# A change to a kernel

A Trainium2 kernel in Tile. Each change is traced through the code before it is run; then its result is given, and at the end why.

## The kernel

This version passes the check below.

~~~python
from contextlib import ExitStack
import concourse.bass as bass
import concourse.tile as tile
from concourse import mybir
from concourse._compat import with_exitstack
from concourse.ap import dram_disjoint_views
from concourse.masks import make_identity, make_upper_triangular
F32 = mybir.dt.float32
BF16 = mybir.dt.bfloat16
I32 = mybir.dt.int32
AF = mybir.ActivationFunctionType
ALU = mybir.AluOpType
AX = mybir.AxisListType
PSUM = bass.MemoryType.PSUM
DRAM = bass.MemoryType.DRAM
P = 128
CH = 512
LN_EPS = 1e-5
NORM_EPS_SQ = 1e-24
LOWEST = -3.0e38
@with_exitstack
def scan_moe_kernel(
    ctx: ExitStack,
    tc: tile.TileContext,
    x: bass.AP,
    choosers: bass.AP,
    prompt_wT: bass.AP,
    x_proj_wT: bass.AP,
    dt_wT: bass.AP,
    dt_bias: bass.AP,
    a_logs: bass.AP,
    ds_: bass.AP,
    w_up: bass.AP,
    w_down: bass.AP,
    out: bass.AP,
):
    nc = tc.nc
    B, L, D = x.shape
    E = w_up.shape[0]
    K = choosers.shape[2] - E
    NS = prompt_wT.shape[1]
    R = dt_wT.shape[0]
    H = w_down.shape[2] * P // D
    J = L // P
    ND = D // P
    NH = H // P
    NCH = L // CH
    JC = CH // P
    XP = R + 2 * NS
    TS = P
    NT = (2 * B * L - E) // TS + E
    SH = 4
    BJ = B * J
    assert K == E == 8 and R == 32 and L % CH == 0 and H == CH
    NQ = 4
    Q = NS // NQ
    G = P // Q
    assert Q * G == P and G == 32
    cst = ctx.enter_context(tc.tile_pool(name="cst", bufs=1))
    lst = ctx.enter_context(tc.tile_pool(name="lst", bufs=4))
    pre = ctx.enter_context(tc.tile_pool(name="pre", bufs=4))
    prep = ctx.enter_context(tc.tile_pool(name="prep", bufs=2))
    scn = ctx.enter_context(tc.tile_pool(name="scn", bufs=2))
    ffn = ctx.enter_context(tc.tile_pool(name="ffn", bufs=2))
    ps_s = ctx.enter_context(tc.tile_pool(name="ps_s", bufs=1, space=PSUM))
    ps_t = ctx.enter_context(tc.tile_pool(name="ps_t", bufs=2, space=PSUM))
    ps_h = ctx.enter_context(tc.tile_pool(name="ps_h", bufs=1, space=PSUM))
    ps_m = ctx.enter_context(tc.tile_pool(name="ps_m", bufs=2, space=PSUM))
    front = ctx.enter_context(ExitStack())
    tok = front.enter_context(tc.tile_pool(name="tok", bufs=8))
    sml = front.enter_context(tc.tile_pool(name="sml", bufs=1))
    dram = ctx.enter_context(tc.tile_pool(name="dram", bufs=1, space=DRAM))
    w_row = cst.tile([P, NT], I32, name="w_row")
    line_of = [cst.tile([P, J], I32, name=f"line_of{b}") for b in range(B)]
    token_of = cst.tile([P, NT], I32, name="token_of")
    first = [cst.tile([K, NCH], F32, name=f"first{b}") for b in range(B)]
    ROWS = B * L + TS
    xn_d = dram.tile([ROWS, D + SH], F32, name="xn")
    acc_d = dram.tile([ROWS, D], F32, name="acc")
    bc_d = [
        [dram.tile([2 * NS, CH], F32, name=f"bc{b}_{c}") for c in range(NCH)] for b in range(B)
    ]
    traced = nc.cur_bb.bb.instructions
    start_of_order = len(traced)
    KE = K + E
    chosen_by = cst.tile([P, ND, KE], F32, name="chosen_by")
    nc.sync.dma_start(chosen_by, choosers)
    assert KE <= G
    x_rows = [x[b].rearrange("(p j) d -> p j d", j=J) for b in range(B)]
    def load_x(b: int, j0: int, pool=tok):
        xt = pool.tile([P, JC, D + SH], F32, tag="tok", name="xt")
        nc.sync.dma_start(xt[:, :, 0:D], x_rows[b][:, j0 : j0 + JC, :])
        return xt
    xts = [load_x(b, j0) for b in range(B) for j0 in range(0, J, JC)]
    ident = cst.tile([P, P], F32, name="ident")
    make_identity(nc, ident)
    for xt in xts:
        nc.gpsimd.memset(xt[:, :, D:], 0.0)
    before = cst.tile([P, P], F32, name="before")
    make_upper_triangular(nc, before, val=1.0, diag=False)
    ones = cst.tile([P, P], F32, name="ones")
    nc.vector.memset(ones, 1.0)
    mask = cst.tile([P, G], F32, name="mask")
    nc.vector.tensor_reduce(mask, ident.rearrange("p (t n) -> p t n", n=Q), AX.X, ALU.add)
    idx_l = sml.tile([P, BJ, K], F32, name="idx_l")
    nc.gpsimd.iota(
        idx_l, pattern=[[0, BJ], [1, K]], base=-K, channel_multiplier=0,
        allow_small_or_imprecise_dtypes=True,
    )
    BK = B * K
    idx_m = sml.tile([P, BK, J], F32, name="idx_m")
    nc.gpsimd.iota(
        idx_m.rearrange("p (b k) j -> p b k j", b=B), pattern=[[0, B], [1, K], [0, J]], base=-K,
        channel_multiplier=0, allow_small_or_imprecise_dtypes=True,
    )
    keep = sml.tile([P, BK, J], F32, name="keep")
    nc.vector.memset(keep, 1.0)
    nc.vector.memset(keep[:, :, 0:1], 0.0)
    keep2 = sml.tile([P, E, BJ], F32, name="keep2")
    nc.vector.memset(keep2, 1.0)
    nc.vector.memset(keep2[:, :, 0:1], 0.0)
    idx_t = cst.tile([P, NT], F32, name="idx_t")
    nc.gpsimd.iota(
        idx_t, pattern=[[1, NT]], base=0, channel_multiplier=0,
        allow_small_or_imprecise_dtypes=True,
    )
    LC = 8
    idx_p = cst.tile([P, P, LC], BF16, name="idx_p")
    nc.gpsimd.iota(
        idx_p, pattern=[[1, P], [0, LC]], base=0, channel_multiplier=0,
        allow_small_or_imprecise_dtypes=True,
    )
    part_p = cst.tile([P, B], F32, name="part_p")
    nc.gpsimd.iota(
        part_p, pattern=[[P, B]], base=0, channel_multiplier=1, allow_small_or_imprecise_dtypes=True
    )
    part_j = cst.tile([P, J], BF16, name="part_j")
    nc.gpsimd.iota(
        part_j, pattern=[[1, J]], base=1, channel_multiplier=0, allow_small_or_imprecise_dtypes=True
    )
    spare = cst.tile([P, 1], F32, name="spare")
    nc.gpsimd.iota(
        spare, pattern=[[0, 1]], base=B * L + 1, channel_multiplier=1,
        allow_small_or_imprecise_dtypes=True,
    )
    zero = cst.tile([P, D + SH], F32, name="zero")
    nc.vector.memset(zero, 0.0)
    te8 = cst.tile([P, NT], F32, name="te8")
    row_p = cst.tile([P, 1], F32, name="row_p")
    nc.gpsimd.iota(
        row_p, pattern=[[0, 1]], base=0, channel_multiplier=1, allow_small_or_imprecise_dtypes=True
    )
    NW = 3
    w13_sb = [cst.tile([P, 2 * ND * H], F32, name=f"w13_{i}") for i in range(NW - 1)]
    w2_sb = [cst.tile([P, NH * D], F32, name=f"w2_{i}") for i in range(NW - 1)]
    at = cst.tile([K, CH], F32, name="at")
    nc.gpsimd.iota(
        at, pattern=[[1, CH]], base=0, channel_multiplier=0, allow_small_or_imprecise_dtypes=True
    )
    begins = cst.tile([K, NCH], F32, name="begins")
    nc.gpsimd.iota(
        begins, pattern=[[-CH, NCH]], base=0, channel_multiplier=0,
        allow_small_or_imprecise_dtypes=True,
    )
    pwT = cst.tile([P, ND, NS], F32, name="pwT")
    nc.sync.dma_start(pwT, prompt_wT.rearrange("(h p) s -> p h s", p=P))
    xpT = cst.tile([P, ND, XP], F32, name="xpT")
    nc.sync.dma_start(xpT, x_proj_wT.rearrange("(h p) c -> p h c", p=P))
    dtT = cst.tile([R, D], F32, name="dtT")
    nc.sync.dma_start(dtT, dt_wT)
    bias = cst.tile([P, ND], F32, name="bias")
    nc.sync.dma_start(bias, dt_bias)
    dcol = cst.tile([P, ND], F32, name="dcol")
    nc.sync.dma_start(dcol, ds_)
    na = cst.tile([P, ND, NS], F32, name="na")
    nc.sync.dma_start(na, a_logs)
    nc.sync.dma_start(xn_d[B * L :, :], zero)
    nc.sync.dma_start(acc_d[B * L :, :], zero[:, 0:D])
    def rsqrt(r, v, shape):
        guess = sml.tile(shape, I32, tag="rs_g", name="rs_g")
        nc.vector.tensor_scalar(guess, v[:].bitcast(I32), 1, None, ALU.logical_shift_right)
        nc.vector.tensor_scalar(
            r[:].bitcast(I32), guess, -1.0, float(0x5F3759DF), ALU.mult, ALU.add
        )
        t = sml.tile(shape, F32, tag="rs_t", name="rs_t")
        for _ in range(3):
            nc.vector.scalar_tensor_tensor(t, v, -0.5, r, ALU.mult, ALU.mult)
            nc.vector.tensor_mul(t, t, r)
            nc.vector.scalar_tensor_tensor(r, t, 1.5, r, ALU.add, ALU.mult)
    sq = sml.tile([P, ND, K], F32, tag="sq_m", name="sq_m")
    nc.vector.tensor_mul(sq, chosen_by[:, :, 0:K], chosen_by[:, :, 0:K])
    pk = ps_m.tile([P, KE + K], F32, tag="m", name="pk")
    for h in range(ND):
        nc.tensor.matmul(pk[:, 0:KE], lhsT=ones, rhs=chosen_by[:, h, :], start=h == 0, stop=h == ND - 1)
    for h in range(ND):
        nc.tensor.matmul(pk[:, KE:], lhsT=ones, rhs=sq[:, h, :], start=h == 0, stop=h == ND - 1)
    chooser = cst.tile([P, ND, G], F32, name="chooser")
    nc.vector.memset(chooser, 0.0)
    nc.vector.scalar_tensor_tensor(
        chooser[:, :, 0:KE], pk[:, 0:KE].unsqueeze(1).to_broadcast([P, ND, KE]), -1.0 / D, chosen_by, ALU.mult,
        ALU.add,
    )
    m_len = sml.tile([P, K], F32, tag="m_len", name="m_len")
    nc.vector.tensor_scalar_max(m_len, pk[:, KE:], NORM_EPS_SQ)
    m_scale = sml.tile([P, K], F32, tag="m_scale", name="m_scale")
    rsqrt(m_scale, m_len, [P, K])
    def small_weights():
        diag = cst.tile([P, ND, P], F32, name="diag")
        for h in range(ND):
            nc.vector.tensor_scalar(diag[:, h, :], ident, dcol[:, h : h + 1], None, ALU.mult)
        cp = cst.tile([K, XP], F32, name="cp")
        nc.vector.memset(cp, 0.0)
        differ = cst.tile([P, ND, K], F32, name="differ")
        nc.vector.tensor_copy(differ[:, :, 0:1], chosen_by[:, :, 0:1])
        nc.vector.tensor_sub(differ[:, :, 1:], chosen_by[:, :, 1:K], chosen_by[:, :, 0 : K - 1])
        pc = ps_m.tile([K, NS], F32, tag="m", name="pc")
        for h in range(ND):
            nc.tensor.matmul(
                pc, lhsT=differ[:, h, :], rhs=pwT[:, h, :], start=h == 0, stop=h == ND - 1
            )
        nc.vector.tensor_copy(cp[:, R + NS :], pc)
        nc.scalar.activation(na, na, AF.Exp)
        nc.vector.tensor_scalar_mul(na, na, -1.0)
        return diag, cp
    def over(v, last_dim):
        return v.unsqueeze(2).to_broadcast([P, v.shape[1], last_dim])
    def first_of_max(v, m, i):
        n = v.shape[1]
        nc.vector.tensor_reduce(m, v, AX.X, ALU.max)
        c = sml.tile([P, n, K], F32, tag="fm_c", name="fm_c", bufs=2)
        nc.vector.tensor_tensor(c, v, over(m, K), ALU.is_equal)
        nc.vector.tensor_mul(c, c, idx_l[:, 0:n, :])
        nc.vector.tensor_reduce(i, c, AX.X, ALU.min)
    def list_tokens(place, of_batch, width: int, tag: str, factors, between=()):
        n = place.shape[1]
        lo_hi = []
        for what, op, by in (("lo", ALU.bitwise_and, P - 1), ("hi", ALU.logical_shift_right, 7)):
            v = lst.tile([P, n], I32, tag=f"{tag}i", name="v", bufs=1)
            nc.vector.tensor_scalar(v, place, by, None, op)
            f = lst.tile([P, n], BF16, tag=f"{tag}{what}", name="f", bufs=1)
            nc.vector.tensor_copy(f, v)
            lo_hi.append(f)
        lo, hi = lo_hi
        pl = ps_m.tile([P, 2, width], F32, tag="m", name="pl")
        for m in range(n // LC):
            own = slice(m * LC, (m + 1) * LC)
            one, num = factors(width)
            nc.vector.tensor_tensor(
                one, idx_p, lo[:, own].unsqueeze(1).to_broadcast([P, P, LC]), ALU.is_equal
            )
            nc.vector.tensor_tensor(
                num[:, 2], idx_p[:, 0:width, :], hi[:, own].unsqueeze(1).to_broadcast([P, width, LC]),
                ALU.is_equal,
            )
            b = of_batch[m]
            j0 = m * LC % J
            nc.scalar.activation(num[:, 0], num[:, 2], AF.Copy, scale=part_p[:, b : b + 1])
            nc.vector.tensor_mul(
                num[:, 1], num[:, 2],
                part_j[:, j0 : j0 + LC].unsqueeze(1).to_broadcast([P, width, LC]),
            )
            for i in range(LC):
                nc.tensor.matmul(
                    pl, lhsT=one[:, :, i], rhs=num[:, 0:2, :, i],
                    start=m == 0 and i == 0, stop=m == n // LC - 1 and i == LC - 1,
                )
            if m < len(between):
                between[m]()
        by_p = lst.tile([P, width], F32, tag=f"{tag}h", name="by_p", bufs=1)
        nc.vector.tensor_scalar_mul(by_p, pl[:, 0, :], float(J))
        tokens = lst.tile([P, width], F32, tag=f"{tag}t", name="tokens", bufs=1)
        nc.vector.tensor_add(tokens, by_p, pl[:, 1, :])
        return tokens
    def front_factors(width: int):
        one = tok.tile([P, P, LC], BF16, tag="tok", name="one")
        num = tok.tile([P, 3, width, LC], BF16, tag="tok", name="num")
        return one, num
    def late_factors(width: int):
        one = lst.tile([P, P, LC], BF16, tag="one", name="one", bufs=1)
        num = lst.tile([P, 3, width, LC], BF16, tag="num", name="num", bufs=1)
        return one, num
    by_chooser = [ps_h.tile([P, CH], F32, tag=f"h{b}", name="by_chooser") for b in range(B)]
    scores = [ps_s.tile([P, JC, JC, G], F32, tag=f"y{b}", name="scores") for b in range(B)]
    st = sml.tile([P, BJ, 6], F32, tag="st", name="st")
    xTs = {}
    def take_stats(k: int):
        for i in range(JC):
            nc.vector.bn_stats(st[:, k * JC + i, :], xts[k][:, i, 0:D])
    def turn_rows(k: int):
        xTs[k] = prep.tile([P, ND, CH], F32, tag="du" if k % 2 else "dl", name="xT")
        for h in range(ND):
            pool, tag = ((ps_m, "m"), (ps_t, "t"))[h]
            pt = pool.tile([P, JC, P], F32, tag=tag, name="pt_x")
            for i in range(JC):
                nc.tensor.transpose(pt[:, i, :], xts[k][:, i, h * P : (h + 1) * P], ident)
            nc.scalar.copy(xTs[k][:, h, :], pt.rearrange("p i t -> p (i t)"))
    def score(ks):
        for h in range(ND):
            for k in ks:
                b, r0 = k * JC // J, k % (J // JC) * G
                nc.tensor.matmul(
                    by_chooser[b][r0 : r0 + G, :], lhsT=chooser[:, h, :], rhs=xTs[k][:, h, :],
                    start=h == 0, stop=h == ND - 1,
                )
    def turn_scores(b: int):
        scT = scn.tile([P, CH], F32, tag="ht", name="scT", bufs=4)
        nc.scalar.copy(scT, by_chooser[b])
        for i in range(JC):
            nc.tensor.transpose(scores[b][:, :, i, :], scT[:, i * P : (i + 1) * P], ident)
    def of_batch(b: int):
        return scores[b].rearrange("p a i c -> p (a i) c")
    def find_norm():
        nm = sml.tile([P, BJ], F32, tag="nm", name="nm")
        nc.vector.tensor_add(nm, st[:, :, 1], st[:, :, 4])
        nc.vector.tensor_scalar_mul(nm, nm, -0.5)
        df = sml.tile([P, BJ], F32, tag="df", name="df")
        nc.vector.tensor_sub(df, st[:, :, 1], st[:, :, 4])
        nc.vector.tensor_mul(df, df, df)
        ve = sml.tile([P, BJ], F32, tag="ve", name="ve")
        nc.vector.tensor_add(ve, st[:, :, 2], st[:, :, 5])
        nc.vector.scalar_tensor_tensor(df, df, D / 4.0, ve, ALU.mult, ALU.add)
        nc.vector.tensor_scalar(ve, df, 1.0 / D, LN_EPS, ALU.mult, ALU.add)
        rstd = sml.tile([P, BJ], F32, tag="rstd", name="rstd")
        rsqrt(rstd, ve, [P, BJ])
        nr = sml.tile([P, BJ], F32, tag="nr", name="nr")
        nc.vector.tensor_mul(nr, nm, rstd)
        return nm, rstd, nr
    def normalize(k: int, on_act: bool):
        for i in range(JC):
            j = k * JC + i
            row = xts[k][:, i, 0:D]
            if on_act:
                nc.scalar.activation(
                    row, row, AF.Identity, bias=nr[:, j : j + 1], scale=rstd[:, j : j + 1]
                )
            else:
                nc.vector.tensor_scalar(
                    row, row, nm[:, j : j + 1], rstd[:, j : j + 1], ALU.add, ALU.mult
                )
        b, j0 = k * JC // J, k * JC % J
        nc.sync.dma_start(
            xn_d[b * L : (b + 1) * L, :].rearrange("(p j) d -> p j d", j=J)[:, j0 : j0 + JC, :],
            xts[k],
        )
    def sort_tokens():
        sc = sml.tile([P, BJ, K], F32, tag="sc", name="sc")
        for b in range(B):
            nc.vector.tensor_tensor(
                sc[:, b * J : (b + 1) * J, :], of_batch(b)[:, :, 0:K],
                m_scale.unsqueeze(1).to_broadcast([P, J, K]), ALU.mult,
            )
        bm = sml.tile([P, BJ], F32, tag="bm", name="bm")
        bk = sml.tile([P, BJ], F32, tag="bk", name="bk")
        first_of_max(sc, bm, bk)
        oh = sml.tile([P, BK, J], F32, tag="both", name="oh")
        nc.vector.tensor_tensor(
            oh.rearrange("p (b k) j -> p b k j", b=B), idx_m.rearrange("p (b k) j -> p b k j", b=B),
            bk.rearrange("p (b j) -> p b j", b=B).unsqueeze(2).to_broadcast([P, B, K, J]),
            ALU.is_equal,
        )
        cum = sml.tile([P, BK, J], F32, tag="cum2", name="cum")
        nc.vector.tensor_tensor_scan(
            cum.rearrange("p k j -> p (k j)"), keep.rearrange("p k j -> p (k j)"),
            oh.rearrange("p k j -> p (k j)"), 0.0, ALU.mult, ALU.add,
        )
        tot = sml.tile([P, BK], F32, tag="tot", name="tot")
        nc.vector.tensor_copy(tot, cum[:, :, J - 1])
        pn = ps_m.tile([P, 2 * BK + B], F32, tag="m", name="pn")
        nc.tensor.matmul(pn[:, 0:BK], lhsT=before, rhs=tot, start=True, stop=True)
        nc.tensor.matmul(pn[:, BK : 2 * BK], lhsT=ones, rhs=tot, start=True, stop=True)
        for b in range(B):
            nc.tensor.matmul(
                pn[0:K, 2 * BK + b : 2 * BK + b + 1], lhsT=tot[:, b * K : (b + 1) * K],
                rhs=ones[:, 0:1], start=True, stop=True,
            )
        cnt = sml.tile([P, BK], F32, tag="cnt", name="cnt")
        nc.vector.tensor_copy(cnt, pn[:, BK : 2 * BK])
        base = sml.tile([P, BK], F32, tag="base", name="base")
        for b in range(B):
            own = slice(b * K, (b + 1) * K)
            nc.vector.tensor_tensor_scan(
                base[:, own], ones[:, 0:K], cnt[:, own], 0.0, ALU.mult, ALU.add
            )
        nc.vector.tensor_sub(base, base, cnt)
        nc.vector.scalar_tensor_tensor(base, base, -1.0, pn[:, 0:BK], ALU.add, ALU.add)
        cntT = sml.tile([K, B], F32, tag="cntT", name="cntT")
        nc.vector.tensor_copy(cntT, pn[0:K, 2 * BK : 2 * BK + B])
        po = ps_m.tile([K, B], F32, tag="m", name="po")
        nc.tensor.matmul(po, lhsT=before[0:K, 0:K], rhs=cntT, start=True, stop=True)
        fst = sml.tile([K, B], F32, tag="fst", name="fst")
        nc.vector.tensor_copy(fst, po)
        nc.vector.tensor_tensor(cum, cum, over(base, J), ALU.add)
        nc.vector.tensor_mul(cum, cum, oh)
        posf = sml.tile([P, BJ], F32, tag="posf", name="posf")
        nc.vector.tensor_reduce(
            posf.rearrange("p (b j) -> p b j", b=B),
            cum.rearrange("p (b k) j -> p b j k", b=B), AX.X, ALU.add,
        )
        pos = cst.tile([P, BJ], I32, name="pos")
        nc.vector.tensor_copy(pos, posf)
        for b in range(B):
            nc.vector.tensor_scalar(first[b], begins, fst[:, b : b + 1], None, ALU.add)
        return pos
    def list_rows(b: int, pos):
        own = slice(b * J, (b + 1) * J)
        tokens = list_tokens(
            pos[:, own], [b] * (J // LC), J, "s", late_factors
        )
        nc.vector.tensor_scalar(line_of[b], tokens, -1.0, None, ALU.add)
    lg = sml.tile([P, BJ, E], F32, tag="lg", name="lg")
    oh_e = sml.tile([P, 2, BJ, E], F32, tag="oh", name="oh_e")
    best = [sml.tile([P, BJ], F32, tag=f"best{i}", name="best") for i in range(2)]
    which = [sml.tile([P, BJ], F32, tag=f"which{i}", name="which") for i in range(2)]
    both = sml.tile([P, E, BJ], F32, tag="both", name="both")
    def choose(b: int):
        own = slice(b * J, (b + 1) * J)
        for i in range(2):
            first_of_max(
                lg[:, own, :] if i else of_batch(b)[:, :, K:KE], best[i][:, own], which[i][:, own]
            )
            nc.vector.tensor_tensor(
                oh_e[:, i, own, :], idx_l[:, own, :], over(which[i][:, own], E), ALU.is_equal
            )
            if i == 0:
                nc.vector.scalar_tensor_tensor(
                    lg[:, own, :], oh_e[:, 0, own, :], LOWEST, of_batch(b)[:, :, K:KE], ALU.mult,
                    ALU.add,
                )
        nc.vector.tensor_add(
            both[:, :, own].rearrange("p e j -> p j e"), oh_e[:, 0, own, :], oh_e[:, 1, own, :]
        )
    def route():
        oh = oh_e
        (m1, m2), (i1, i2) = best, which
        (m1, m2), (i1, i2) = best, which
        cum = sml.tile([P, E, BJ], F32, tag="cum2", name="cum2")
        nc.vector.tensor_tensor_scan(
            cum.rearrange("p e j -> p (e j)"), keep2.rearrange("p e j -> p (e j)"),
            both.rearrange("p e j -> p (e j)"), 0.0, ALU.mult, ALU.add,
        )
        tot = sml.tile([P, E], F32, tag="tot2", name="tot2")
        nc.vector.tensor_copy(tot, cum[:, :, BJ - 1])
        pn = ps_m.tile([P, 2 * E], F32, tag="m", name="pn2")
        nc.tensor.matmul(pn[:, 0:E], lhsT=before, rhs=tot, start=True, stop=True)
        nc.tensor.matmul(pn[:, E:], lhsT=ones, rhs=tot, start=True, stop=True)
        normalize(n_x - 1, False)
        n_i = sml.tile([P, E], I32, tag="n_i", name="n_i")
        nc.vector.tensor_scalar(n_i, pn[:, E:], float(TS - 1), None, ALU.add)
        nc.vector.tensor_scalar(
            n_i, n_i, TS.bit_length() - 1, None, ALU.logical_shift_right
        )
        nt = sml.tile([P, E], F32, tag="nt", name="nt")
        nc.vector.tensor_copy(nt, n_i)
        end = sml.tile([P, E], F32, tag="end", name="end")
        nc.vector.tensor_tensor_scan(end, ones[:, 0:E], nt, 0.0, ALU.mult, ALU.add)
        base = sml.tile([P, E], F32, tag="base2", name="base2")
        nc.vector.tensor_sub(base, end, nt)
        nc.vector.tensor_scalar(base, base, float(TS), -1.0, ALU.mult, ALU.add)
        nc.vector.tensor_add(base, base, pn[:, 0:E])
        nc.vector.tensor_tensor(cum, cum, over(base, BJ), ALU.add)
        at = sml.tile([P, 2, BJ, E], F32, tag="at", name="at_slot")
        for i in range(2):
            nc.vector.tensor_mul(at[:, i], oh[:, i], cum.rearrange("p e j -> p j e"))
        sf = sml.tile([P, 2, BJ], F32, tag="sf", name="sf")
        nc.vector.tensor_reduce(sf, at, AX.X, ALU.add)
        slot = sml.tile([P, 2 * BJ], I32, tag="slot", name="slot")
        nc.vector.tensor_copy(slot, sf.rearrange("p i j -> p (i j)"))
        def find_weights():
            ge = sml.tile([P, NT, E], F32, tag="ge", name="ge")
            nc.vector.tensor_tensor(
                ge, over(idx_t, E), end.unsqueeze(1).to_broadcast([P, NT, E]), ALU.is_ge
            )
            te = sml.tile([P, NT], F32, tag="te", name="te")
            nc.vector.tensor_reduce(te, ge, AX.X, ALU.add)
            nc.vector.tensor_scalar_min(te, te, float(E - 1))
            nc.vector.tensor_scalar(te8, te, -float(E), None, ALU.add)
            held = sml.tile([P, NT], F32, tag="held", name="held")
            nc.vector.memset(held[:, 0:NW], 0.0)
            nc.vector.tensor_tensor(held[:, NW:], te[:, NW:], te[:, : NT - NW], ALU.is_equal)
            nc.vector.tensor_scalar(held, held, float(E * P), row_p, ALU.mult, ALU.add)
            nc.vector.scalar_tensor_tensor(w_row, te, float(P), held, ALU.mult, ALU.add)
            for t in tiles[: NW - 1]:
                t.load_up()
                t.load_down()
        def find_shares():
            share = sml.tile([P, BJ, SH], F32, tag="share", name="share")
            nc.vector.tensor_copy(share[:, :, 0], i1)
            nc.vector.tensor_copy(share[:, :, 3], i2)
            nc.vector.tensor_sub(m2, m2, m1)
            nc.vector.tensor_mul(m2, m2, rstd)
            nc.scalar.activation(m2, m2, AF.Exp)
            nc.vector.tensor_scalar_add(m1, m2, 1.0)
            nc.vector.reciprocal(m1, m1)
            nc.vector.tensor_mul(share[:, :, 1], m2, m1)
            nc.vector.tensor_sub(share[:, :, 2], m1, share[:, :, 1])
            for b in range(B):
                nc.sync.dma_start(
                    xn_d[b * L : (b + 1) * L, D:].rearrange("(p j) c -> p j c", j=J),
                    share[:, b * J : (b + 1) * J, :],
                )
        tokens = list_tokens(
            slot, [m * LC // J % B for m in range(2 * BJ // LC)], NT, "e", front_factors,
            [lambda: None, find_weights, lambda: None, find_shares],
        )
        none = sml.tile([P, NT], F32, tag="none", name="none")
        nc.vector.tensor_scalar(none, tokens, 0.0, spare, ALU.is_equal, ALU.mult)
        nc.vector.scalar_tensor_tensor(token_of, tokens, -1.0, none, ALU.add, ALU.add)
    def gather_scan(b: int, c: int):
        xs = pre.tile([P, JC, D + SH], F32, tag="tok", name="xs")
        for i in range(JC):
            q = c * JC + i
            nc.gpsimd.indirect_dma_start(
                out=xs[:, i, :], out_offset=None, in_=xn_d,
                in_offset=bass.IndirectOffsetOnAxis(ap=line_of[b][:, q : q + 1], axis=0),
            )
        return xs
    class Piece:
        def __init__(self, b: int, c: int):
            self.b, self.c = b, c
            self.zs, self.ys, self.bts = [None] * NQ, [None] * ND, [None] * NQ
        def gather(self):
            self.xs = gather_scan(self.b, self.c)
        def turn(self, h: int):
            if h == 0:
                self.u = pre.tile([P, ND, CH], F32, tag="tok", name="u")
            pt = ps_m.tile([P, JC, P], F32, tag="m", name="pt_u")
            for i in range(JC):
                nc.tensor.transpose(pt[:, i, :], self.xs[:, i, h * P : (h + 1) * P], ident)
            nc.scalar.copy(self.u[:, h, :], pt.rearrange("p i t -> p (i t)"))
        def find_members(self):
            b, c = self.b, self.c
            self.member = scn.tile([K, CH], F32, tag="member", name="member", bufs=1)
            nc.vector.tensor_scalar(self.member, at, first[b][:, c : c + 1], None, ALU.is_ge)
        def project(self, h: int):
            if h == 0:
                self.px = ps_m.tile([XP, CH], F32, tag="m", name="px")
            nc.tensor.matmul(
                self.px, lhsT=xpT[:, h, :], rhs=self.u[:, h, :], start=h == 0, stop=False
            )
        def end_projection(self):
            nc.tensor.matmul(self.px, lhsT=cp, rhs=self.member, start=False, stop=True)
            self.xd = prep.tile([XP, CH], F32, tag="xd", name="xd")
            nc.scalar.copy(self.xd, self.px)
            nc.sync.dma_start(bc_d[self.b][self.c], self.xd[R:XP, :])
        def load_z(self, q: int):
            z = scn.tile([P, CH // G, G], F32, tag=f"z{q}", name="z", bufs=1)
            rows = bc_d[self.b][self.c][NS + q * Q : NS + (q + 1) * Q, :]
            nc.sync.dma_start(
                z.rearrange("p a t -> p (a t)"),
                rows.unsqueeze(0).to_broadcast([G, Q, CH]),
            )
            self.zs[q] = z
        def mask_z(self, q: int):
            z = self.zs[q]
            nc.vector.tensor_mul(z, z, mask.unsqueeze(1).to_broadcast([P, CH // G, G]))
        def load_b(self, q: int):
            bt = scn.tile([P, Q, CH], F32, tag="b", name="bt")
            nc.sync.dma_start(
                bt, bc_d[self.b][self.c][q * Q : (q + 1) * Q, :].partition_broadcast(P)
            )
            self.bts[q] = bt
        def step_size(self, h: int):
            if h == 0:
                self.e = pre.tile([P, ND, CH], F32, tag="tok", name="e")
                self.r = pre.tile([P, ND, CH], F32, tag="tok", name="r")
            pd = ps_m.tile([P, CH], F32, tag="m", name="pd")
            nc.tensor.matmul(
                pd, lhsT=dtT[:, h * P : (h + 1) * P], rhs=self.xd[0:R, :], start=True, stop=True
            )
            nc.scalar.activation(self.e[:, h, :], pd, AF.Abs, bias=bias[:, h : h + 1])
            nc.scalar.activation(self.r[:, h, :], pd, AF.Relu, bias=bias[:, h : h + 1])
        def decay_of_one(self, h: int):
            if h == 0:
                self.w = scn.tile([P, ND, CH], F32, tag="w", name="w", bufs=1)
            nc.scalar.activation(self.e[:, h, :], self.e[:, h, :], AF.Exp, scale=-1.0)
            nc.scalar.activation(self.w[:, h, :], self.e[:, h, :], AF.Identity, bias=ones[:, 0:1])
        def log(self):
            self.dl = prep.tile([P, ND, CH], F32, tag="dl", name="dl")
            nc.scalar.activation(self.dl, self.w, AF.Ln)
        def series(self, i: int):
            if i == 0:
                nc.vector.scalar_tensor_tensor(
                    self.e, self.w, 1.0, self.e, ALU.subtract, ALU.subtract
                )
            elif i == 1:
                nc.vector.tensor_sub(self.r, self.r, self.e)
            elif i == 2:
                nc.vector.tensor_add(self.dl, self.dl, self.r)
            else:
                self.du = prep.tile([P, ND, CH], F32, tag="du", name="du")
                nc.vector.tensor_mul(self.du, self.dl, self.u)
        def begin(self, h: int):
            y = ps_s.tile([P, JC, P], F32, tag=f"y{h}", name=f"y{h}")
            for i in range(JC):
                nc.tensor.matmul(
                    y[:, i, :], lhsT=self.u[:, h, i * P : (i + 1) * P], rhs=diag[:, h, :],
                    start=i == 0, stop=False, skip_group_check=True,
                )
            self.ys[h] = y
        def take_sums(self, h: int):
            if h == 0:
                self.yt = late.tile([P, JC, D], F32, tag="yt", name="yt", bufs=2)
            nc.scalar.copy(self.yt[:, :, h * P : (h + 1) * P], self.ys[h])
        def add_sums(self, to):
            add_rows(
                to,
                [
                    (line_of[self.b][:, self.c * JC + i : self.c * JC + i + 1], self.yt[:, i, :])
                    for i in range(JC)
                ],
            )
    carry = cst.tile([P, NQ, ND, Q], F32, name="carry")
    class Step:
        def __init__(self, piece: Piece, q: int, h: int):
            self.piece, self.q, self.h = piece, q, h
            self.da, self.bu, self.ht = [None] * Q, [None] * Q, [None] * JC
        def decay(self, i: int):
            n = self.q * Q + i
            self.da[i] = scn.tile([P, CH], F32, tag="da", name="da", bufs=6)
            nc.scalar.activation(
                self.da[i], self.piece.dl[:, self.h, :], AF.Exp, scale=na[:, self.h, n : n + 1]
            )
        def feed(self, i: int):
            self.bu[i] = scn.tile([P, CH], F32, tag="bu", name="bu", bufs=3)
            nc.vector.tensor_mul(
                self.bu[i], self.piece.du[:, self.h, :], self.piece.bts[self.q][:, i, :]
            )
        def scan(self, i: int):
            p, q, h = self.piece, self.q, self.h
            if i == 0:
                self.hs = late.tile([P, CH, Q], F32, tag="hs", name="hs", bufs=3)
            start = carry[:, q, h, i : i + 1] if p.c else 0.0
            nc.vector.tensor_tensor_scan(
                self.hs[:, :, i], self.da[i], self.bu[i], start, ALU.mult, ALU.add
            )
        def keep_last(self):
            if self.piece.c < NCH - 1:
                nc.scalar.copy(carry[:, self.q, self.h, :], self.hs[:, CH - 1, :])
        def turn(self, i: int):
            pt = ps_t.tile([P, P // G, P], F32, tag="t", name="pt_s")
            for j in range(P // G):
                t0 = i * P + j * G
                nc.tensor.transpose(
                    pt[:, j, :], self.hs[:, t0 : t0 + G, :].rearrange("p t n -> p (t n)"), ident
                )
            self.ht[i] = scn.tile([P, P // G, P], F32, tag="ht", name="ht", bufs=4)
            nc.scalar.copy(self.ht[i], pt)
        def contract(self, i: int):
            p, q = self.piece, self.q
            for j in range(P // G):
                nc.tensor.matmul(
                    p.ys[self.h][j * G : (j + 1) * G, i, :],
                    lhsT=p.zs[q][:, i * (P // G) + j, :], rhs=self.ht[i][:, j, :],
                    start=False, stop=q == NQ - 1, skip_group_check=True,
                )
    out_rows = out.rearrange("b l d -> (b l) d")
    after = mybir.DependencyInfo(mybir.DependencyClass.Sync, mybir.DependencyReason.DATA)
    behind = mybir.DependencyInfo(mybir.DependencyClass.NoSync, mybir.DependencyReason.DATA)
    adding = []
    def wait_for_adds(ins):
        for other in adding:
            tc.add_manual_dep(ins, other.name, after, reason="rows added")
    def add_rows(to, parts):
        now = []
        for numbers, rows in parts:
            ins = nc.gpsimd.indirect_dma_start(
                out=to, out_offset=bass.IndirectOffsetOnAxis(ap=numbers, axis=0),
                in_=rows, in_offset=None, compute_op=ALU.add,
            ).ins
            for other in now:
                tc.declare_no_dep(ins, other, reason="different rows")
            wait_for_adds(ins)
            now.append(ins)
        adding[:] = now
    up_rows = w_up.rearrange("e p c -> (e p) c")
    down_rows = w_down.rearrange("e p c -> (e p) c")
    class Tile:
        def __init__(self, t: int):
            self.t = t
        def fetch(self, to, rows):
            nc.gpsimd.indirect_dma_start(
                out=to[self.t % NW], out_offset=None, in_=rows,
                in_offset=bass.IndirectOffsetOnAxis(ap=w_row[:, self.t : self.t + 1], axis=0),
                bounds_check=E * P - 1, oob_is_err=False,
            )
        def load_up(self):
            self.fetch(w13_sb, up_rows)
        def load_down(self):
            self.fetch(w2_sb, down_rows)
        def load_rows(self):
            self.xg = ffn.tile([P, D + SH], F32, tag="xg", name="xg_sb", bufs=4)
            nc.gpsimd.indirect_dma_start(
                out=self.xg, out_offset=None, in_=xn_d,
                in_offset=bass.IndirectOffsetOnAxis(ap=token_of[:, self.t : self.t + 1], axis=0),
            )
        def turn(self):
            xg = self.xg
            pt = ps_m.tile([P, ND, P], F32, tag="m", name="pt_g")
            for h in range(ND):
                nc.tensor.transpose(pt[:, h, :], xg[:, h * P : (h + 1) * P], ident)
            self.xT = ffn.tile([P, ND, TS], F32, tag="xT", name="xT")
            nc.scalar.copy(self.xT, pt)
            self.own = ffn.tile([P, 1], F32, tag="own", name="own", bufs=6)
            nc.vector.scalar_tensor_tensor(
                self.own, xg[:, D : D + 1], te8[:, self.t : self.t + 1], xg[:, D + 2 : D + 3],
                ALU.is_equal, ALU.mult,
            )
        def up(self, i: int):
            wk = w13_sb[self.t % NW][:, i * ND * H : (i + 1) * ND * H].rearrange(
                "p (h f) -> p h f", h=ND
            )
            p = ps_h.tile([P, NH, TS], F32, tag=f"h{i}", name=f"p{i}_ps")
            for f in range(NH):
                for h in range(ND):
                    nc.tensor.matmul(
                        p[:, f, :], lhsT=wk[:, h, f * P : (f + 1) * P], rhs=self.xT[:, h, :],
                        start=h == 0, stop=h == ND - 1,
                    )
            if i == 0:
                self.p1 = p
                self.s = ffn.tile([P, NH, TS], F32, tag="t", name="t_sb")
                nc.scalar.activation(self.s, p, AF.Tanh, scale=0.5)
            else:
                self.p3 = p
        def silu(self):
            nc.vector.scalar_tensor_tensor(self.s, self.s, 1.0, self.p1, ALU.add, ALU.mult)
        def gate(self):
            self.g = ffn.tile([P, NH, TS], F32, tag="g", name="g")
            nc.vector.scalar_tensor_tensor(self.g, self.s, 0.5, self.p3, ALU.mult, ALU.mult)
        def down(self):
            w2 = w2_sb[self.t % NW].rearrange("p (f d) -> p f d", f=NH)
            py = ps_m.tile([P, D], F32, tag="m", name="py")
            for f in range(NH):
                nc.tensor.matmul(
                    py, lhsT=self.g[:, f, :], rhs=w2[:, f, :], start=f == 0, stop=f == NH - 1
                )
            yo = ffn.tile([P, D], F32, tag="yo", name="yo", bufs=3)
            nc.scalar.activation(self.own, self.own, AF.Identity, bias=self.xg[:, D + 1 : D + 2])
            nc.scalar.activation(yo, py, AF.Copy, scale=self.own)
            add_rows(acc_d, [(token_of[:, self.t : self.t + 1], yo)])
    pieces = [Piece(b, c) for b in range(B) for c in range(NCH)]
    tiles = [Tile(t) for t in range(NT)]
    n_x = len(xts)
    acc_rows = [(acc_d[r : r + CH, :], x.rearrange("b l d -> (b l) d")[r : r + CH, :]) for r in range(0, B * L, CH)]
    def begin_sums(k: int):
        nc.sync.dma_start(*acc_rows[k])
    for k in range(n_x):
        take_stats(k)
        turn_rows(k)
        if k % 2 == 0 and k:
            score((k - 2, k - 1))
        if k == n_x // 2:
            turn_scores(0)
        if k < n_x // 2:
            begin_sums(k)
    score((n_x - 2, n_x - 1))
    turn_scores(1)
    nm, rstd, nr = find_norm()
    for k in range(n_x - 1):
        normalize(k, True)
    for b in range(B):
        choose(b)
    for k in range(n_x // 2, n_x):
        begin_sums(k)
    route()
    for t in tiles[:NW]:
        t.load_rows()
    pos = sort_tokens()
    diag, cp = small_weights()
    front.close()
    late = ctx.enter_context(tc.tile_pool(name="late", bufs=1))
    w13_sb.append(late.tile([P, 2 * ND * H], F32, name=f"w13_{NW - 1}"))
    w2_sb.append(late.tile([P, NH * D], F32, name=f"w2_{NW - 1}"))
    tiles[NW - 1].load_up()
    tiles[NW - 1].load_down()
    NSUB = Q
    steps = [Step(p, q, h) for p in pieces for q in range(NQ) for h in range(ND)]
    SP_ = NQ * ND
    later = {}
    now = 0
    def vector_work(t: int):
        for when in sorted(later):
            later[when] = [(u, do) for u, do in later[when] if u > t or do()]
    def part_up(t: int, i: int):
        def do():
            vector_work(t - 1)
            tiles[t].up(i)
            later.setdefault(now + 2, []).append((t, tiles[t].silu if i == 0 else tiles[t].gate))
            if i == 1 and t + NW < NT:
                tiles[t + NW].load_up()
        return do
    def part_down(t: int):
        def do():
            if t + 2 < NT:
                turn_tile(t + 2)
            vector_work(t)
            tiles[t].down()
            if t + NW < NT:
                tiles[t + NW].load_down()
        return do
    def turn_tile(t: int):
        tiles[t].turn()
        if t + NW < NT:
            tiles[t + NW].load_rows()
    jobs = []
    for t in range(NT + 1):
        if t < NT:
            jobs += [part_up(t, 0), part_up(t, 1)]
        if t > 0:
            jobs.append(part_down(t - 1))
    turn_tile(0)
    turn_tile(1)
    p = pieces[0]
    lead = [
        [lambda: list_rows(0, pos)], [p.gather], [], [], [], [lambda: p.turn(0)],
        [lambda: p.turn(1), p.find_members],
        [lambda: p.project(0), lambda: p.project(1), p.end_projection],
        [lambda: p.load_b(0), *(lambda q=q: p.load_z(q) for q in range(NQ)), lambda: p.step_size(0)],
        [lambda: p.decay_of_one(0), lambda: p.step_size(1), lambda: p.decay_of_one(1), p.log, lambda: p.series(0),
         lambda: p.series(1)],
        [lambda: p.series(2), lambda: p.series(3)],
        [lambda: p.begin(0), lambda: p.begin(1)], [lambda: p.mask_z(0)],
    ]
    ahead = len(lead)
    for n, more in enumerate(lead):
        jobs[n]()
        for do in more:
            do()
        now += 1
        for _, do in later.pop(now, []):
            do()
    for i in range(Q):
        steps[0].decay(i)
    steps[0].feed(0)
    given = ahead
    n_places = NSUB * (len(steps) - 4)
    plan = {}
    n_all = NSUB * (len(steps) + 1)
    on_pe, on_dve = [0.0] * n_all, [0.0] * n_all
    def at_place(step: int, place: int, do, pe: float = 0.0, dve: float = 0.0):
        step, place = step + place // NSUB, place % NSUB
        plan.setdefault((step, place), []).append(do)
        on_pe[step * NSUB + place] += pe
        on_dve[step * NSUB + place] += dve
    for n, p in enumerate(pieces):
        s0 = n * SP_
        for q in range(1, NQ):
            at_place(max(s0 + 2 * q - 3, 0), NSUB - 1 if n or q > 1 else 0, lambda p=p, q=q: p.load_b(q))
        if n:
            s1 = s0 - SP_
            at_place(max(s1 - 1, 0), 1 if n > 1 else 0, p.gather)
            for h in range(ND):
                at_place(s1 + 1, 2 + h, lambda p=p, h=h: p.turn(h), 0.5)
                at_place(s1 + 2, 1 + 2 * h, lambda p=p, h=h: p.project(h), 0.95)
                at_place(s1 + 3 + h, 2 - 2 * h, lambda p=p, h=h: p.step_size(h), 1.0)
                at_place(s1, 16 + 2 * h, lambda p=p, h=h: p.decay_of_one(h))
            at_place(s1, 20, p.log)
            for i, place in enumerate((21, 22, 25, 26)):
                at_place(s1, place, lambda p=p, i=i: p.series(i), 0.0, 1.1)
            at_place(s1 + 2, 0, p.find_members, 0.0, 0.5)
            at_place(s1 + 3, 0, p.end_projection, 0.95)
            for q, load, use in ((0, 16, 22), (1, 20, 27), (2, 29, 33), (3, 37, 41)):
                at_place(s1, load, lambda p=p, q=q: p.load_z(q))
                at_place(s1, use, lambda p=p, q=q: p.mask_z(q), 0.0, 0.6)
            at_place(s1 + 5, NSUB - 1, lambda p=p: p.load_b(0))
            at_place(s0, 3, lambda p=p: p.begin(0), 0.9)
            at_place(s0 + 1, 1, lambda p=p: p.begin(1), 0.9)
        s2 = s0 + SP_
        to = acc_d if n + 1 < len(pieces) else out_rows
        at_place(s2, 0, lambda p=p: p.take_sums(0))
        at_place(s2, 3, lambda p=p: p.take_sums(1))
        at_place(s2 + (n + 1 < len(pieces)), 0 if n + 1 < len(pieces) else 3, lambda p=p, to=to: p.add_sums(to))
    at_place(2, 3, lambda: list_rows(1, pos), 2.5, 4.0)
    for q in range(1, NQ):
        at_place(2 * q - 1, 2, lambda q=q: pieces[0].mask_z(q), 0.0, 0.6)
    for n in range(NSUB * len(steps)):
        on_dve[n] += 1.75
        if n >= NSUB:
            on_pe[n] += (0.0, 0.9, 0.9, 1.1)[n % NSUB]
    PART, PART_DVE = 2.05, 0.5
    left = len(jobs) - ahead
    ratio = (sum(on_pe[:n_places]) + left * PART) / (sum(on_dve[:n_places]) + left * PART_DVE)
    pe_now = dve_now = 0.0
    copied = False
    for k in range(len(steps) + 1):
        step = steps[k] if k < len(steps) else None
        before_ = steps[k - 1] if k else None
        for i in range(NSUB):
            if step:
                if i + 1 < NSUB:
                    step.feed(i + 1)
                elif k + 1 < len(steps):
                    steps[k + 1].feed(0)
                step.scan(i)
                if k + 1 < len(steps):
                    steps[k + 1].decay(i)
            if before_:
                if i == 0:
                    before_.keep_last()
                elif i < 3:
                    before_.turn(2 * i - 2)
                    before_.turn(2 * i - 1)
                else:
                    for n in range(JC):
                        before_.contract(n)
            for do in plan.pop((k, i), []):
                do()
            place = k * NSUB + i
            pe_now += on_pe[place]
            dve_now += on_dve[place]
            while given < len(jobs) and (
                pe_now + PART / 2 < ratio * dve_now or place >= n_places
            ):
                jobs[given]()
                given += 1
                pe_now += PART
                dve_now += PART_DVE
            for _, do in later.pop(now, []):
                do()
            now += 1
            if given == len(jobs) and not copied:
                copied = True
                for r0 in range(0, B * L, L):
                    wait_for_adds(
                        nc.sync.dma_start(out_rows[r0 : r0 + L, :], acc_d[r0 : r0 + L, :]).ins
                    )
    assert not plan and not later and copied
    order = {}
    for ins in traced[start_of_order:]:
        if ins.engine in order:
            tc.add_manual_dep(ins, order[ins.engine].name, behind, reason="in the order of the text")
        order[ins.engine] = ins
def kernel(
    L0_attn_x, L0_attn_means, L0_attn_prompt_weight, L0_attn_x_proj_weight,
    L0_attn_dt_projs_weight, L0_attn_dt_projs_bias, L0_attn_A_logs, L0_attn_Ds,
    L0_ffn_w_gate, L0_ffn_w1, L0_ffn_w3, L0_ffn_w2,
):
    import numpy as np
    import concourse.bacc as bacc
    from concourse.bass_utils import run_bass_kernel_spmd
    def columns(v):
        v = np.asarray(v)
        return v.reshape(-1, P, *v.shape[1:]).swapaxes(0, 1)
    def rows(w):
        w = np.asarray(w)
        return w.reshape(w.shape[0], -1, P, w.shape[2]).swapaxes(1, 2).reshape(w.shape[0], P, -1)
    ins = {
        "x": L0_attn_x,
        "choosers": columns(np.concatenate([np.asarray(L0_attn_means).T, np.asarray(L0_ffn_w_gate)], axis=1)),
        "prompt_wT": np.asarray(L0_attn_prompt_weight).T,
        "x_proj_wT": np.asarray(L0_attn_x_proj_weight).T,
        "dt_wT": np.asarray(L0_attn_dt_projs_weight).T,
        "dt_bias": columns(L0_attn_dt_projs_bias),
        "a_logs": columns(L0_attn_A_logs),
        "ds": columns(L0_attn_Ds),
        "w_up": np.concatenate([rows(L0_ffn_w1), rows(L0_ffn_w3)], axis=2),
        "w_down": rows(L0_ffn_w2),
    }
    ins = {f"in_{k}_dram": np.ascontiguousarray(v) for k, v in ins.items()}
    nc = bacc.Bacc("TRN2", target_bir_lowering=False, num_devices=1)
    args = [
        nc.dram_tensor(k, v.shape, mybir.dt.from_np(v.dtype), kind="ExternalInput").ap()
        for k, v in ins.items()
    ]
    shape = ins["in_x_dram"].shape
    args.append(nc.dram_tensor("out_0_dram", shape, F32, kind="ExternalOutput").ap())
    with tile.TileContext(nc) as tc:
        scan_moe_kernel(tc, *args)
    r = run_bass_kernel_spmd(nc, [ins], core_ids=[0])
    return r.results[0]["out_0_dram"]
~~~

## The check

Each version is built for the chip and then run in the instruction-level simulator with its race detector on. The run must end, and the outputs must be finite and agree with the reference within bounds. A version can fail by a data race, a semaphore race, a deadlock, NaN or inf, wrong values, a read of memory that it has not written, or a refusal by the build. The simulator fills memory that was never written with NaN and refuses most reads of bytes that still belong to an earlier tile. Tile gives a tile its slot at its first write; tiles of one tag take their slots in the order in which the code first writes them, while other ready work may be reordered; a deadlock over slots is found when the kernel is built. The race detector takes semaphore waits and drains, with what follows from them, as order. Queue order serves between TensorE's matmuls and transposes, except in the row-tile case below; on another engine it does not order a compute instruction's write after an earlier compute instruction's read, whatever the distance. It also counts as data races, when nothing orders them, two engines on one PSUM bank and 32-partition quadrant, reads included; two matmuls from different row tiles of one tiling mode into one bank and quadrant; and two Pool instructions in which different Q7 cores both read or both write the same 16 partitions, the cores being counted from each operand's start partition. A wait on an engine's compute instruction covers its earlier compute instructions. Most reads of SBUF or PSUM bytes last written under another tensor's name are refused, padding included.

## Change 1, to the kernel above

~~~diff
--- before.py
+++ after.py
@@ -50,6 +50,7 @@
     TS = P
     NT = (2 * B * L - E) // TS + E
     SH = 4
+    HC = CH // 2
     BJ = B * J
     assert K == E == 8 and R == 32 and L % CH == 0 and H == CH
     NQ = 4
@@ -166,8 +167,9 @@
     nc.sync.dma_start(pwT, prompt_wT.rearrange("(h p) s -> p h s", p=P))
     xpT = cst.tile([P, ND, XP], F32, name="xpT")
     nc.sync.dma_start(xpT, x_proj_wT.rearrange("(h p) c -> p h c", p=P))
-    dtT = cst.tile([R, D], F32, name="dtT")
-    nc.sync.dma_start(dtT, dt_wT)
+    dtT = cst.tile([XP + R, D], F32, name="dtT")
+    for t in range(2):
+        nc.sync.dma_start(dtT[t * XP : t * XP + R, :], dt_wT)
     bias = cst.tile([P, ND], F32, name="bias")
     nc.sync.dma_start(bias, dt_bias)
     dcol = cst.tile([P, ND], F32, name="dcol")
@@ -533,15 +535,25 @@
             nc.vector.tensor_scalar(self.member, at, first[b][:, c : c + 1], None, ALU.is_ge)
         def project(self, h: int):
             if h == 0:
-                self.px = ps_m.tile([XP, CH], F32, tag="m", name="px")
-            nc.tensor.matmul(
-                self.px, lhsT=xpT[:, h, :], rhs=self.u[:, h, :], start=h == 0, stop=False
-            )
+                self.px = ps_m.tile([2 * XP, HC], F32, tag="m", name="px")
+            for t in range(2):
+                nc.tensor.matmul(
+                    self.px[t * XP : (t + 1) * XP, :], lhsT=xpT[:, h, :],
+                    rhs=self.u[:, h, t * HC : (t + 1) * HC], start=h == 0, stop=False,
+                )
         def end_projection(self):
-            nc.tensor.matmul(self.px, lhsT=cp, rhs=self.member, start=False, stop=True)
-            self.xd = prep.tile([XP, CH], F32, tag="xd", name="xd")
+            for t in range(2):
+                nc.tensor.matmul(
+                    self.px[t * XP : (t + 1) * XP, :], lhsT=cp,
+                    rhs=self.member[:, t * HC : (t + 1) * HC], start=False, stop=True,
+                )
+            self.xd = prep.tile([2 * XP, HC], F32, tag="xd", name="xd")
             nc.scalar.copy(self.xd, self.px)
-            nc.sync.dma_start(bc_d[self.b][self.c], self.xd[R:XP, :])
+            for t in range(2):
+                nc.sync.dma_start(
+                    bc_d[self.b][self.c][:, t * HC : (t + 1) * HC],
+                    self.xd[t * XP + R : (t + 1) * XP, :],
+                )
         def load_z(self, q: int):
             z = scn.tile([P, CH // G, G], F32, tag=f"z{q}", name="z", bufs=1)
             rows = bc_d[self.b][self.c][NS + q * Q : NS + (q + 1) * Q, :]
@@ -559,14 +571,19 @@
                 bt, bc_d[self.b][self.c][q * Q : (q + 1) * Q, :].partition_broadcast(P)
             )
             self.bts[q] = bt
+        def size_products(self):
+            self.pd = [ps_m.tile([P, CH], F32, tag="m", name="pd") for _ in range(ND)]
+            for h, t in ((0, 0), (1, 1), (0, 1), (1, 0)):
+                nc.tensor.matmul(
+                    self.pd[h][:, t * HC : (t + 1) * HC],
+                    lhsT=dtT[t * XP : t * XP + R, h * P : (h + 1) * P],
+                    rhs=self.xd[t * XP : t * XP + R, :], start=True, stop=True, skip_group_check=True,
+                )
         def step_size(self, h: int):
             if h == 0:
                 self.e = pre.tile([P, ND, CH], F32, tag="tok", name="e")
                 self.r = pre.tile([P, ND, CH], F32, tag="tok", name="r")
-            pd = ps_m.tile([P, CH], F32, tag="m", name="pd")
-            nc.tensor.matmul(
-                pd, lhsT=dtT[:, h * P : (h + 1) * P], rhs=self.xd[0:R, :], start=True, stop=True
-            )
+            pd = self.pd[h]
             nc.scalar.activation(self.e[:, h, :], pd, AF.Abs, bias=bias[:, h : h + 1])
             nc.scalar.activation(self.r[:, h, :], pd, AF.Relu, bias=bias[:, h : h + 1])
         def decay_of_one(self, h: int):
@@ -815,8 +832,8 @@
         [lambda: list_rows(0, pos)], [p.gather], [], [], [], [lambda: p.turn(0)],
         [lambda: p.turn(1), p.find_members],
         [lambda: p.project(0), lambda: p.project(1), p.end_projection],
-        [lambda: p.load_b(0), *(lambda q=q: p.load_z(q) for q in range(NQ)), lambda: p.step_size(0)],
-        [lambda: p.decay_of_one(0), lambda: p.step_size(1), lambda: p.decay_of_one(1), p.log, lambda: p.series(0),
+        [lambda: p.load_b(0), *(lambda q=q: p.load_z(q) for q in range(NQ)), p.size_products, lambda: p.step_size(0), lambda: p.step_size(1)],
+        [lambda: p.decay_of_one(0), lambda: p.decay_of_one(1), p.log, lambda: p.series(0),
          lambda: p.series(1)],
         [lambda: p.series(2), lambda: p.series(3)],
         [lambda: p.begin(0), lambda: p.begin(1)], [lambda: p.mask_z(0)],
@@ -849,16 +866,17 @@
         if n:
             s1 = s0 - SP_
             at_place(max(s1 - 1, 0), 1 if n > 1 else 0, p.gather)
+            at_place(s1 + 3, 2, p.size_products, 1.1)
             for h in range(ND):
                 at_place(s1 + 1, 2 + h, lambda p=p, h=h: p.turn(h), 0.5)
-                at_place(s1 + 2, 1 + 2 * h, lambda p=p, h=h: p.project(h), 0.95)
-                at_place(s1 + 3 + h, 2 - 2 * h, lambda p=p, h=h: p.step_size(h), 1.0)
+                at_place(s1 + 2, 1 + 2 * h, lambda p=p, h=h: p.project(h), 0.55)
+                at_place(s1 + 3, 2, lambda p=p, h=h: p.step_size(h))
                 at_place(s1, 16 + 2 * h, lambda p=p, h=h: p.decay_of_one(h))
             at_place(s1, 20, p.log)
             for i, place in enumerate((21, 22, 25, 26)):
                 at_place(s1, place, lambda p=p, i=i: p.series(i), 0.0, 1.1)
             at_place(s1 + 2, 0, p.find_members, 0.0, 0.5)
-            at_place(s1 + 3, 0, p.end_projection, 0.95)
+            at_place(s1 + 3, 0, p.end_projection, 0.55)
             for q, load, use in ((0, 16, 22), (1, 20, 27), (2, 29, 33), (3, 37, 41)):
                 at_place(s1, load, lambda p=p, q=q: p.load_z(q))
                 at_place(s1, use, lambda p=p, q=q: p.mask_z(q), 0.0, 0.6)
~~~

### Trace

1. The hunks, in the diff's order.
- `HC = CH // 2` is a new constant, 256.
- `dtT` grows to `[XP + R, D]` and is loaded twice, at partitions 0 and `XP`.
- `project` and `end_projection`: `px` (PSUM, tag "m") and `xd` (tag "xd") become `[2 * XP, HC]`. There are two matmuls per step and two DMAs into `bc_d`.
- New `size_products`: two `pd` tiles of tag "m" and four matmuls. `step_size` now only reads `self.pd[h]`.
- `lead`: `size_products` and both `step_size` calls share one entry.
- `plan`: `size_products` and both `step_size` calls sit at `(s1 + 3, 2)`, and the PE weights change.

2. Sizes. The input shapes are not printed. `turn_rows` indexes a pair of pools by `h`, and `size_products` uses h in {0, 1}, so ND = 2 and D = 256. `Q * G == P`, `G == 32` and `NQ = 4` give Q = 4 and NS = 16. Then XP = 32 + 2·16 = 64, 2·XP = 128 and XP + R = 96. Both partition counts fit in 128. `dtT` keeps 1024 bytes a partition, and `xd` shrinks from 2048 to 1024 bytes, so no space sum is needed.

3. Are unwritten rows of `dtT` read? The DMAs write partitions 0–31 and 64–95. `lhsT=dtT[t * XP : t * XP + R, ...]` reads exactly those ranges. Partitions 32–63 are never written and never read.

4. Accumulation in `px`, which is 256 fp32 wide, half a bank. `project(0)` issues t=0 into partitions 0–63 and t=1 into 64–127, both with `start=True`. Does the second start wipe the first group? The Trainium skill, "PSUM — Partial Sum Buffer", states that `first_mm` clears bits over the bank only on the 32-partition quadrants the matmul writes, and that groups in different quadrants of one bank are independent. Its warning concerns groups that share a quadrant. Here t=0 owns quadrants 0–1 and t=1 owns quadrants 2–3. `project(1)` adds to each, and `end_projection` adds `cp` against `member` and stops each.

5. Row tiles into `px`. `xpT` and `u` start at partition 0 with 128 rows. `cp` and `member` start at partition 0 with 8 rows. The t=0 and t=1 matmuls differ only in the output's start partition, 0 or 64, which is a column tile at a legal position. No two of them come from different row tiles onto one quadrant.

6. `xd` and `bc_d`. `nc.scalar.copy(self.xd, self.px)` copies all 128 × 256 elements, each written in step 4. For t=0, `xd[32:64]` goes to `bc_d[:, 0:256]`. For t=1, `xd[96:128]` goes to `bc_d[:, 256:512]`. `bc_d` has 2·NS = 32 rows, so the shapes agree and the destinations are disjoint. `load_z` and `load_b` read both halves of a tracked DRAM tile and are traced after both writes: `end_projection` is at place 12 of the piece's round, and the earliest `load_z` is at place 16.

7. Slots of tag "m" (`ps_m`, `bufs=2`). `size_products` holds both slots. `px` was released by the copy in `end_projection`. An earlier `py` or `pt_g` is released by an activation or copy traced before this point. The readers of `pd`, `step_size(0)` and `step_size(1)`, follow directly:
- In `lead`, they are in the same entry.
- In `plan`, `(s1 + 3, 2)` gets `size_products` appended before the `for h` loop, so the pop order is products, step 0, step 1. `jobs[given]()` runs only after that.

No third "m" tile is written ahead of those readers, so no slot cycle forms.

8. Tag "tok" in `pre` (`bufs=4`). `e` and `r` are still allocated at `(s1 + 3, 2)`. The old `step_size(0)` also sat at `s1 + 3 + 0`, place 2 − 0. `step_size(1)` moves earlier, from `(s1 + 4, 0)`, and allocates nothing. `decay_of_one(0)` at place 16 and `decay_of_one(1)` at place 18 follow the writes of `e` at place 14.

9. The four matmuls of `size_products`, in issue order. Each `pd` is `[128, 512]` fp32, one full bank, called A for h=0 and B for h=1. The weights have 32 rows and 128 columns, so every output covers all four quadrants.
- M1 (0,0): operands at partitions 0–31, bank A, columns 0–255.
- M2 (1,1): operands at 64–95, bank B, columns 256–511.
- M3 (0,1): operands at 64–95, bank A, columns 256–511.
- M4 (1,0): operands at 0–31, bank B, columns 0–255.

`lhsT` and `rhs` start at the same partition, 0 or 64, so the tile positions are legal.

10. Values, if the four ran apart. M3's `start=True` clears bank A's bits but leaves M1's data, and nothing accumulates afterwards. Token half t of `xd` lands in columns t·256 onward, matching the slices of `u`. The numbers would be right and each bank would be fully written.

11. Do two row tiles meet in one bank? Bank A receives M1 from row tile 0 and M3 from row tile 64. Bank B receives M2 from row tile 64 and M4 from row tile 0. All four use the same mode, 32 rows by 128 columns. The PSUM page quotes the vendor: different row tiles cannot access one bank at the same time, and software must synchronize them. It also records the collision for two TensorE writes from different row tiles of one tiling mode into one bank and quadrant. Disjoint columns do not help, because the unit guarded is bank × quadrant.

12. What orders M1 before M3? The Trainium skill, "TensorE: Matmul & The Clock Gate", states that matmuls start and end in program order, yet those on distinct row groups run concurrently, starting a few nanoseconds apart.
- Adjacent matmuls in the interleaved order go to different banks, but M2 standing between M1 and M3 is neither a semaphore wait nor a drain.
- Tile gives two TensorE instructions on one bank queue order only.
- The closing loop adds `behind`, which is `DependencyClass.NoSync`.
- All four read an `xd` made by one copy, so the wait on ScalarE is met at M1.
- M2 may wait for bank B's slot, but that wait is on an earlier reader of the slot, which does not follow from M1's completion.

No printed line puts a wait on M1 ahead of M3, or on M2 ahead of M4. The check excludes queue order across row tiles, so both pairs are unordered.

13. Weighing. Steps 3 to 8 close, and step 10 finds no value fault. The pair M1/M3 arises on every schedule, first in `lead` for `pieces[0]`, with M2/M4 right behind it. A build refusal would come earlier, but the printed operands break no stated rule. The forecast is a PSUM bank conflict between row tiles on `self.pd[0]`, reported as a data race.

Verdict before the run: it fails with a data race (chance of passing: 10 in 100).

### Result

The version failed with a data race.

~~~text
PsumBankConflict: PSUM bank conflict (core 0): PE WRITE(pd_1024) and the earlier PE WRITE(pd_1024) both use PSUM bank 6, partitions 0-31, and nothing orders them: the earlier instruction is PE instruction #348 and engine PE is only synchronized with PE instructions through #339. PSUM collision: two Tensor Engine matmuls from different row tiles (stationary operands at SBUF partitions 0 and 64, tiling mode 32x128) write the same PSUM bank quadrant (partitions 0-127 and 0-127) without ordering. The PE array runs different row tiles of one tiling mode concurrently; on trn2 this is NRT error 1004 (PSUM_COLLISION) at 4 or more fp32 columns per matmul and silently wrong sums at 1-2 columns.
Prior Instruction I-1026 :  PE Matmult wait:S[Activation_49]>=72 out=[dt.float32@pd_1024_set:[[512, 128], [1, 256]]] in=[dt.float32@xd_997_set:[[256, 32], [1, 256]], dt.float32@dtT_186_set:[[256, 32], [1, 128]]] start_tensor_calc=True stop_tensor_calc=True tile_size=(32, 128) tile_position=(0, 0) 
Current Instruction I-1028 :  PE Matmult out=[dt.float32@pd_1024_set+256:[[512, 128], [1, 256]]] in=[dt.float32@xd_997_set+16384:[[256, 32], [1, 256]], dt.float32@dtT_186_set+16384:[[256, 32], [1, 128]]] start_tensor_calc=True stop_tensor_calc=True tile_size=(32, 128) tile_position=(64, 0)  update:S[PE_49]+=3
~~~

## Trying a fix

Steps 11 and 12 found this fault. I-1026 is M1, writing `pd_1024` from row tile 0; I-1028 is M3, writing the same tile at offset 256 from row tile 64. PE is ordered only through #339, and M1 is #348.

~~~diff
--- before.py
+++ after.py
@@ -573,8 +573,8 @@
             self.bts[q] = bt
         def size_products(self):
-            self.pd = [ps_m.tile([P, CH], F32, tag="m", name="pd") for _ in range(ND)]
+            self.pd = [ps_m.tile([P, ND, HC], F32, tag="m", name="pd") for _ in range(2)]
             for h, t in ((0, 0), (1, 1), (0, 1), (1, 0)):
                 nc.tensor.matmul(
-                    self.pd[h][:, t * HC : (t + 1) * HC],
+                    self.pd[t][:, h, :],
                     lhsT=dtT[t * XP : t * XP + R, h * P : (h + 1) * P],
                     rhs=self.xd[t * XP : t * XP + R, :], start=True, stop=True, skip_group_check=True,
@@ -584,7 +584,9 @@
                 self.e = pre.tile([P, ND, CH], F32, tag="tok", name="e")
                 self.r = pre.tile([P, ND, CH], F32, tag="tok", name="r")
-            pd = self.pd[h]
-            nc.scalar.activation(self.e[:, h, :], pd, AF.Abs, bias=bias[:, h : h + 1])
-            nc.scalar.activation(self.r[:, h, :], pd, AF.Relu, bias=bias[:, h : h + 1])
+            for t in range(2):
+                own = slice(t * HC, (t + 1) * HC)
+                pd = self.pd[t][:, h, :]
+                nc.scalar.activation(self.e[:, h, own], pd, AF.Abs, bias=bias[:, h : h + 1])
+                nc.scalar.activation(self.r[:, h, own], pd, AF.Relu, bias=bias[:, h : h + 1])
         def decay_of_one(self, h: int):
             if h == 0:
~~~

Each `pd` tile now belongs to one row tile: M1 and M4 share bank 0's role, M2 and M3 the other, so queue order serves both pairs. A tile holds 2 × 256 fp32, still one bank, and two "m" slots are used as before. Each `step_size` runs four half-width activations over all columns. The remaining risk is a fault hidden behind the first, such as one in the `bc_d` halves or later slot reuse; it looks small. Chance of passing: 88 in 100.

The patched version passed the check.

The pass confirms that, with `self.pd` indexed by `t`, queue order serves the writes to each bank, and no hidden fault appeared under the check; the patched version was not run on a chip. The patch cures the fault, M2/M4 included, and keeps the row tiling, the matmul order and the two "m" slots. It gives up full-width activations: each `step_size` issues four instead of two.

## Why change 1 failed

The deciding rule comes from the Trainium skill, "PSUM — Partial Sum Buffer": different row tiles must not access one bank at once, and software has to order them. The original `step_size` had one matmul per `pd`, so no such pair existed.

The collision is a measured chip error, but whether the matmul issued between the two keeps them apart in time on a chip is not run.

The trace in hindsight. Steps 11 and 12 decided it, and they hold. Step 5's "differ only in the output's start partition" leaves out the columns of `rhs`, which also differ but do not change the row tile.

Step 2 inferred the unprinted shapes; the message confirms D = 256, R = 32 and the start at partition 64. It also confirms step 12's ScalarE wait at M1. Step 13's placing in `pieces[0]` is likely, but the message names no piece. The second pair, M2/M4, went unreported and is absent from the patched version. That version keeps the split `px`, the two-part `dtT` and both "m" slots held, and its pass shows no fault in what steps 3 to 8 looked at.

To carry over. When a change moves matmul operands to a second start partition, list for each PSUM bank and quadrant the row tiles of one tiling mode that write it. Where there are two, give each row tile its own PSUM tile, or have the later matmul wait for the earlier one to complete. Disjoint columns or an interleaved issue order do not order two row tiles on one bank and quadrant.
